# A change to a kernel

A Trainium2 kernel in raw Bass. Each change is traced through the code before it is run; then its result is given, and at the end why.

## The inputs

From the reference program:

~~~python
kernel_name = 'mk_conv_attn_hybrid_d2_conv_nchw256_r4_91917a'
~~~

The reference program's inputs, by name, type and shape:

~~~text
x: float32 [32, 64, 32, 32]
L0_conv_info_w: float32 [16, 64]
L0_conv_info_b: float32 [16]
L0_conv_mask_w: float32 [16, 64]
L0_conv_mask_b: float32 [16]
L0_conv_out_w: float32 [64, 256]
L0_conv_out_b: float32 [64]
L1_attn_Wq: float32 [64, 64]
L1_attn_Wk: float32 [64, 64]
L1_attn_Wv: float32 [64, 64]
L1_attn_Wm: float32 [64, 64]
L1_attn_W1: float32 [128, 128]
L1_attn_W2: float32 [128, 64]
L1_attn_g1: float32 [64]
L1_attn_b1: float32 [64]
L1_attn_g2: float32 [64]
L1_attn_b2: float32 [64]
L1_ffn_gate_w: float32 [64, 8]
L1_ffn_gate_b: float32 [8]
L1_ffn_W1: float32 [8, 64, 128]
L1_ffn_b1: float32 [8, 128]
L1_ffn_W2: float32 [8, 128, 64]
L1_ffn_b2: float32 [8, 64]
~~~

## The kernel

This version passes the check below. Parts that the changes do not touch are left out, as marked.

~~~python
from contextlib import ExitStack
import numpy as np
import concourse.bass as bass
from concourse import mybir
F32 = mybir.dt.float32
F32R = mybir.dt.float32r
I32 = mybir.dt.int32
ALU = mybir.AluOpType
ACT = mybir.ActivationFunctionType
AX_X = mybir.AxisListType.X
P = 128
C = 64
IMGS = 32
T = 1024
PAIRS = IMGS // 2
G = 2
GROUPS = PAIRS // G
CH = 512
NCH = T // CH
TB = T // P
IC = 16
E = 8
# ... lines 23 to 27 left out
VW = P + 2
LN_EPS = 1e-5
# ... lines 30 to 41 left out
B_IM, B_OUT, G1, B1, G2, B2, B1E, B2E = 0, 1, 2, 3, 4, 5, 8, 16
NREP = 6
NSEL = 2 * EP
NORMS = 2 * TB
# ... lines 46 to 48 left out
SCHEDULE = [
# ... lines 50 to 55 left out
    ("norm_1.0", ""), ("weights_1", "Y"), ("features_1.0", ""), ("norm_1.1", "H"), ("features_1.1", ""),
    ("query.0", ""), ("query.1", "Y"), ("key.0", ""), ("key.1", "H"), ("key_value.0", ""),
    ("key_value.1", ""), ("kv_turn.0", ""), ("kv_turn.1", ""), ("kv_values.0", ""), ("kv_values.1", ""),
    ("denominator", "Y"), ("numerator.0", ""), ("numerator.1", ""), ("attended.0", ""), ("attended.1", ""),
    ("message.0", ""), ("message.1", ""), ("rstd_2", ""), ("norm_2.0", ""), ("norm_2.1", "HY"),
    ("features_2.0", ""), ("features_2.1", "H"), ("hidden_0.0", ""), ("hidden_0.1", ""), ("hidden_1.0", ""),
    ("hidden_1.1", ""), ("hidden_out.1", ""), ("hidden_out.0", "Y"), ("tokens_3.0", ""), ("tokens_3.1", ""),
    ("rstd_3", "HY"), ("norm_3.0", ""), ("norm_3.1", "H"), ("features_3.0", ""), ("features_3.1", "Y"),
# ... lines 64 to 71 stand in the diff
BATCHES = US // BATCH
ALL = "".join(steps for _, steps in SCHEDULE)
TAIL = "".join(steps for _, steps in SCHEDULE[:[name for name, _ in SCHEDULE].index("first_unit")])
assert ALL.count(FIRST) == ALL.count(SECOND) == BATCHES and TAIL.endswith(SECOND)
assert FIRST + FIRST not in ALL + ALL and SECOND + SECOND not in ALL + ALL
def build(nc, x, wpack, w1e, reps, out):
    xd = x.rearrange("(n two) c t -> n (two c) t", two=2)
    od = out.rearrange("(n two) c t -> n (two c) t", two=2)
    with ExitStack() as ctx:
        def sb(name, shape, dt=F32):
            return ctx.enter_context(nc.sbuf_tensor(name, shape, dt))
        def sem(name):
            return ctx.enter_context(nc.semaphore(name))
        def sems(name):
            return [sem(f"{name}{g}") for g in range(G)]
        W = sb("W", [P, NW])
        X = sb("X", [P, G, T])
        XB = sb("XB", [P, 2, G, T])
        XN = sb("XN", [P, G, T])
        T1 = sb("T1", [P, G, T])
        T2 = sb("T2", [P, G, T])
        BIG = sb("BIG", [P, G, 4, T])
        IM = sb("IM", [P, G, 2, CH], F32R)
        XF = sb("XF", [P, 2, G, T])
        CWB = sb("CWB", [P, G, E, T])
        RT = sb("RT", [P, G, 5 * P + NORMS])
        CWR = sb("CWR", [P, G, P])
        gates_hbm = nc.dram_tensor("gates_hbm", (G, 2 * E, T), F32).ap()
        KS = sb("KS", [P, G, NCH, 3, HEADS])
        SPREAD = sb("SPREAD", [P, 2, P])
        GWZ = sb("GWZ", [P, 3 * 2 * E])
        GB = sb("GB", [P, 1])
        SM = sb("SM", [P, 4, G, NORMS])
        H = sb("H", [P, 2, 2, CH])
        TM = sb("TM", [P, 2, CH])
        WMC = sb("WMC", [P, P])
        W2C = sb("W2C", [P, C])
        W1G = sb("W1G", [P, HID])
        BH = sb("BH", [P, 1])
        BT = sb("BT", [P, 1])
        BI = sb("BI", [P, 2, 2])
        W1E = sb("W1E", [P, E, HID])
        B2S = sb("B2S", [P, 2, EP])
        REP = sb("REP", [P, NREP, P], F32R)
        ST = sb("ST", [P, G, 32])
        def psum(name, columns):
            return ctx.enter_context(nc.psum_tensor(name, [P, columns], F32))
        R = [psum(f"R{s}", T) for s in range(G)]
        HP = [psum(f"HP{k}", 2 * CH) for k in range(BATCH)]
# ... lines 121 to 123 left out
        def w(name, rows=slice(0, P)):
            a, n = COLS[name]
            return W[rows, a:a + n]
        def col(k, rows=slice(0, P)):
            a = COLS["cols"][0] + k
            return W[rows, a:a + 1]
# ... lines 130 to 132 left out
        def half(c):
            return slice(c * CH, (c + 1) * CH)
        def crossed(c):
            return [(r, r ^ c) for r in range(2)]
        def quarter(c, h):
            return slice(c * CH + h * CH // 2, c * CH + (h + 1) * CH // 2)
        def token_blocks(c):
            return slice(c * TB // NCH, (c + 1) * TB // NCH)
        def img(k):
            return slice(k * C, (k + 1) * C)
        Q = [BIG[:, s, 0, :] for s in range(G)]
# ... lines 144 to 150 stand in the diff
        U = [[BIG[:, s, k, :] for k in range(2)] for s in range(G)]
        RZ = BIG[:, 0, 2, 0:CH // 2]
        LG = BIG[:, 1, 0, 0:T // 4]
        HA = [[BIG[:, s, 2 + k, :] for k in range(2)] for s in range(G)]
        HR = [BIG[:, k // 2, 2 * (k % 2), :].rearrange("p (k t) -> p k t", k=2) for k in range(FREE)]
        w_in = sem("w_in")
        r_in = sem("r_in")
        bi_in = sem("bi_in")
        e_in = sem("e_in")
        b_in = sem("b_in")
        act_prep = sem("act_prep")
# ... lines 162 to 167 stand in the diff
        gn_avg = sem("gn_avg")
        gn_var = sem("gn_var")
        gn_done = sem("gn_done")
        im_ps = sem("im_ps")
        im_act = sem("im_act")
        hl_high = sem("hl_high")
        hl_done = sem("hl_done")
        rep_ps = sems("rep_ps")
        ir_done = sems("ir_done")
        prod_done = sems("prod_done")
        oc_ps = sems("oc_ps")
        oc_act = sems("oc_act")
        x1_done = sems("x1_done")
        ln_ps = sems("ln_ps")
# ... lines 182 to 186 left out
        xs_done = sems("xs_done")
# ... lines 188 to 210 left out
        u_in = sems("u_in")
# ... lines 212 to 226 left out
        cwt_done = sem("cwt_done")
# ... lines 228 to 236 left out
        ones_set = sems("ones_set")
        dve_prep = sem("dve_prep")
        chain = sem("chain")
        router = sem("router")
# ... lines 241 to 243 left out
        BOTH = range(G)
# ... lines 245 to 248 left out
        def at(n, c):
            return (n - 1) * NCH + c + 1
        LAST = NCH - 1
# ... lines 252 to 261 left out
        def strip(kind, s, c):
            q = 2 * (s ^ kind) + c
            return slice(32 * q, 32 * q + 32)
        def gt(k):
            return RT[:, :, P * k:P * k + P]
        def rows(t):
# ... lines 268 to 270 left out
        def turn(a, b, c, par, parts):
            stages, started, left = {}, None, None
            if c is not None:
                ends, left = parts(None, c, 1 - par)
                stages["finish_1"] = ends.get("finish_1")
            if b is not None:
                ends, started = parts(None, b, par)
                stages["finish_0"] = ends.get("finish_0")
                routing, _ = parts(b, None, 1 - par)
                stages.update((name, routing.get(name)) for name in ROUTER)
# ... lines 281 to 287 stand in the diff
                    stages[name]()
                if name == "first_unit":
                    left, at_step = started, {FIRST: 0, SECOND: 0}
                for step in steps:
                    if left:
                        left(step, at_step[step])
                    at_step[step] += 1
        def turns(eng, parts, apart=0):
            turn(0, None, None, 0, parts)
            turn(1, 0, None, 1, parts)
            for i in range(GROUPS // 2 - 1 - apart):
                turn(i * 2 + 2, i * 2 + 1, i * 2, 0, parts)
                turn(i * 2 + 3, i * 2 + 2, i * 2 + 1, 1, parts)
            for a in range(GROUPS - 2 * apart, GROUPS):
# ... lines 302 to 307 stand in the diff
            return isinstance(a, int) and a == 0
        block = ctx.enter_context(nc.Block())
        @block.sync
        def _(sp):
            for s in range(G):
                sp.dma_start(X[:, s, :], xd[s]).then_inc(x_in[s], 16)
            sp.dma_start(W[:, :], wpack).then_inc(w_in, 16)
# ... lines 315 to 317 left out
            im_bias = wpack[:, COLS["cols"][0] + B_IM:COLS["cols"][0] + B_IM + 2]
            for q in range(4):
                there = slice(32 * q, 32 * q + 32)
                sp.dma_start(by_image(raw_reps)[there, :, 0, :], rep[0:32, :, 0, :]).then_inc(r_in, 16)
                sp.dma_start(by_image(raw_reps)[there, :, 1:3, :], rep[32:64, :, 1:3, :]).then_inc(r_in, 16)
# ... lines 323 to 328 stand in the diff
            for i, (s, c) in enumerate(PIECES):
                for r, k in crossed(c):
                    n = HEADS // 2
                    for h in range(2):
                        at_head = 32 * i + HEADS * h + n * r
                        sp.dma_start(SPREAD[at_head:at_head + n, h, :], heads[n * k:n * k + n, :]).then_inc(h_in, 16)
# ... lines 335 to 340 left out
            for i in range(P // E):
                sp.dma_start(GB[E * i:E * i + E, :], gb).then_inc(gb_in, 16)
            masks = COLS["headmask"][0]
            swaps = COLS["ident"][0]
            sp.wait_ge(prep_done, 1)
            for r, k in crossed(1):
                sp.dma_start(HM2[img(r), P:2 * P], wpack[img(k), masks:masks + P]).then_inc(swap_in, 16)
                sp.dma_start(SWAP[img(r), :], wpack[img(k), swaps:swaps + P]).then_inc(swap_in, 16)
            def parts(a, b, par):
                def attention_input(slots):
                    for s in slots:
                        sp.wait_ge(num_ps[s], at(a + 1, LAST))
# ... lines 353 to 365 stand in the diff
                    spread(0)
                def spread(s):
                    for signal, experts in ((cw_first[s], slice(0, 2)), (cw_rest[s], slice(2, E))):
                        for k in range(2):
                            rows = gates_hbm[s, E * k:E * k + E, :][experts]
                            sp.dma_start(CWB[img(k), s, experts, :],
                                         rows.unsqueeze(0).broadcast_to([C, experts.stop - experts.start, T]))\
                                .then_inc(signal, 16)
                def last_weights():
                    if exists(a - 1):
                        sp.wait_ge(comb_done, a * US)
                    spread(1)
                def store(s):
                    sp.wait_ge(acc_done, b * US + (s + 1) * CH_UNITS)
                    sp.dma_start(od[b * G + s], XB[:, 1 - par, s, :]).then_inc(out_done[s], 16)
                return {**slotwise("features_1", next_input), **slotwise("message", attention_input), "gate_rows": gate_weights,
                        "weights_1": last_weights, "finish_0": lambda: store(0), "finish_1": lambda: store(1)}, lambda step, m: None
            turns(sp, parts, apart=1)
            for s in range(G):
                sp.wait_ge(out_done[s], GROUPS * 16)
        @block.tensor
        def _(pe):
            mm = nc.tensor.matmul
            pe.wait_ge(w_in, 16)
            mm(YP[0][:, 0:P], w("wm_t"), w("center"), start=True, stop=True)
# ... lines 391 to 405 stand in the diff
                    if n == 0 and starting(a):
                        pe.wait_ge(prep_done, 1)
                        pe.wait_ge(act_prep, 2)
# ... lines 409 to 415 stand in the diff
                        else:
                            pe.wait_ge(prod_done[s], at(a * 4 + (n + 1) // 3 + n // 3, LAST))
# ... lines 418 to 424 stand in the diff
                    for s, c in pieces(slots):
# ... lines 426 to 433 stand in the diff
                def tokens(s, c, src):
                    for j in blocks(c):
                        last = nc.tensor.transpose(R[s][:, P * j:P * j + P], src[:, s, P * j:P * j + P], w("ident"))
                    return last
# ... lines 438 to 444 stand in the diff
                        for j in blocks(c):
                            last = nc.tensor.transpose(R[s][:, P * j:P * j + P], V[s][:, j, 0:P], w("ident"))
                        last.then_inc(ln_back[s], 1)
                def features(k, slots):
                    for s, c in pieces(slots):
                        pe.wait_ge(ln_tok[s], at(a * LNS + k, c))
                        tokens(s, c, T1).then_inc(ln_back[s], 1)
                def query(slots):
                    for s in slots:
                        pe.wait_ge(xb_part[s], at(a + 1, LAST))
                        for c in range(NCH):
                            for r, k in crossed(c):
                                last = mm(R[s][img(k), half(c)], w("wq", img(r))[:, img(r)], XN[img(r), s, half(c)],
                                          start=True, stop=True)
                            last.then_inc(qk_ps[s], 1)
                def by_token(s, c, src, weights):
                    for j in blocks(c):
                        last = mm(R[s][:, P * j:P * j + P], src[:, s, P * j:P * j + P], weights,
                                  start=True, stop=True)
                    return last
                def key(slots):
                    for s, c in pieces(slots):
                        pe.wait_ge(qk_done[s], at(a * 2 + 1, c))
                        by_token(s, c, XN, w("wk")).then_inc(qk_ps[s], 1)
                def key_value(slots):
                    for s in slots:
                        pe.wait_ge(qk_done[s], at(a * 2 + 2, LAST))
                        pe.wait_ge(ones_set[s], a + 1)
                        for j in range(TB):
                            last = mm(R[s][:, 0:VW], K[s][:, P * j:P * j + P], V[s][:, j, :],
                                      start=(j == 0), stop=(j == TB - 1))
                        last.then_inc(kv_ps[s], 1)
                def kv_turn(slots):
# ... lines 478 to 484 left out
                def kv_values(slots):
                    for s in slots:
                        pe.wait_ge(kvt_done[s], a + 1)
                        for c in range(NCH):
                            last = mm(R[s][:, P * c:P * c + P], KXT[:, s, C * c:C * c + P], w("wv"), start=True, stop=True)
                        last.then_inc(kvm_ps[s], 1)
                def denominator():
                    for s in range(G):
                        pe.wait_ge(ks_done[s], at(a + 1, LAST))
                    for h in range(2):
                        for i, (s, c) in enumerate(PIECES):
                            last = mm(R[G - 1][32 * i:32 * i + 32, CH:CH + CH // 2],
# ... lines 497 to 499 left out
                def numerator(slots):
                    for s in slots:
# ... lines 502 to 504 left out
                        for c in range(NCH):
                            for r, k in crossed(c):
                                last = mm(R[s][img(k), half(c)], KVM[img(r), s, c, img(k)], Q[s][img(r), half(c)],
                                          start=True, stop=True)
                            last.then_inc(num_ps[s], 1)
                def attended(slots):
# ... lines 511 to 513 left out
                    for s, c in pieces(slots):
                        i = PIECES.index((s, c))
                        rows = slice(32 * i, 32 * i + 32)
                        pe.wait_ge(num_done[s], at(a + 1, c))
                        for h in range(2):
                            last = mm(R[s][:, quarter(c, h)], SPREAD[rows, h, :], RZ[rows, :], start=True, stop=True)
                        last.then_inc(rz_ps[s], 1)
                def message(slots):
# ... lines 522 to 533 left out
                def hidden_out(slots):
                    for s, c in pieces(slots):
                        pe.wait_ge(h_done[s], at(a * 2 + 2, c))
                        for k in range(2):
                            last = mm(R[s][img(k), half(c)], W2C[:, :], HA[s][k][:, half(c)],
                                      start=True, stop=True)
                        last.then_inc(y2_ps[s], 1)
                def tokens_3(slots):
                    for s, c in pieces(slots):
                        pe.wait_ge(y2_done[s], at(a + 1, c))
                        tokens(s, c, T1).then_inc(ln_ps[s], 1)
                def centre_4(slots):
                    for s, c in pieces(slots):
                        pe.wait_ge(x2_done[s], at(a + 1, c))
                        by_token(s, c, XB[:, par, :, :], w("center")).then_inc(ln_ps[s], 1)
                def gates():
                    for s in range(G):
                        pe.wait_ge(xf_done[s], at(a + 1, LAST))
                    for part in range(2):
                        for s in range(G):
                            for h in range(2):
                                strip = 32 * (2 * s + h)
                                tokens_4 = XF[:, par, s, :].rearrange("p (q r t) -> p r q t", r=4, t=P)[:, 2 * h + part, :, :]
                                last = mm(R[0][strip:strip + 32, 0:T // 4], GWZ[:, 2 * E * (1 - part):2 * E * (3 - part)], tokens_4,
                                          start=(part == 0), stop=(part == 1))
                    last.then_inc(gate_ps, 1)
                def gate_tokens():
                    pe.wait_ge(lg_copied, a + 1)
                    for q in range(2):
                        last = nc.tensor.transpose(R[1][:, CH + P * q:CH + P * q + P], LG[:, P * q:P * q + P], w("ident"))
                    last.then_inc(lgt_ps, 1)
                def gate_rows():
                    pe.wait_ge(cw_done, a + 1)
                    if exists(a + 1):
                        pe.wait_ge(im_act, nth(a + 2, G - 1))
                    for s in range(G):
                        last = nc.tensor.transpose(R[s][:, 0:P], RT[:, s, 0:P], w("ident"))
                    last.then_inc(cwt_ps, 1)
                def first_layers(m):
                    for u in batch(m):
# ... lines 574 to 579 stand in the diff
                            pe.wait_ge(gelu_done, b * US + u + 1 - BATCH)
                        elif u >= BATCH or exists(b - 1):
                            pe.wait_ge(comb_done, b * US + u + 1 - BATCH)
                        for k in range(2):
                            last = mm(HP[u % BATCH][:, half(k)], W1E[img(k), e, :], XF[img(k), 1 - par, s, half(c)],
                                      start=True, stop=True)
                        last.then_inc(l1_ps, 1)
                def second_layers(m):
                    for u in batch(m):
                        s, e, c = unit(u)
                        pe.wait_ge(gelu_done, b * US + u + 1)
                        if last_group(b):
                            if u < FREE:
                                pe.wait_ge(cwt_done, b + 1)
                            else:
                                pe.wait_ge(comb_done, b * US + u + 1 - FREE)
                        for k in range(2):
                            last = mm(sums_of(b, u)[img(k), :], w("w2e")[:, C * e:C * e + C], activated(b, u)[:, k, :],
                                      start=True, stop=True)
                        last.then_inc(y_ps, 1)
# ... lines 600 to 621 left out
            turns(pe, parts)
        @block.scalar
        def _(act):
            f = nc.scalar.activation
            act.wait_ge(r_in, 128)
            f(REP[:, :, :], raw_reps.rearrange("p (n c) -> p n c", c=P), ACT.Copy).then_inc(act_prep, 1)
            act.wait_ge(bi_in, 128)
# ... lines 629 to 647 stand in the diff
                        f(T2[:, s, half(c)], R[s][:, half(c)], ACT.Square).then_inc(ln_sq[s], 1)
# ... lines 649 to 654 stand in the diff
                        f(XB[:, par, s, half(c)], R[s][:, half(c)], ACT.Identity, bias=col(B2)).then_inc(xb_part[s], 1)
                def message_norm(slots):
                    for s, c in pieces(slots):
                        act.wait_ge(ln_back[s], at(a * LNS + 2, c))
                        f(U[s][0][C:P, half(c)], R[s][img(0), half(c)], ACT.Copy)
                        f(U[s][1][C:P, half(c)], R[s][img(1), half(c)], ACT.Copy).then_inc(msg_norm[s], 1)
                def features_4(slots):
                    copy_out(ln_back, a * LNS + 4, XF[:, par, :, :], xf_done, slots)
                def copy_out(ready, n, dst, done, slots):
                    for s, c in pieces(slots):
                        act.wait_ge(ready[s], at(n, c))
                        f(dst[:, s, half(c)], R[s][:, half(c)], ACT.Copy).then_inc(done[s], 1)
                def exponential(n, slots):
                    for s, c in pieces(slots):
                        act.wait_ge(qk_ps[s], at(a * 2 + n, c))
                        f(T1[:, s, half(c)], R[s][:, half(c)], ACT.Exp).then_inc(qk_exp[s], 1)
                def kv_turn(slots):
# ... lines 672 to 675 left out
                def numerator(slots):
                    for s, c in pieces(slots):
                        act.wait_ge(num_ps[s], at(a + 1, c))
                        f(T1[:, s, half(c)], R[s][:, half(c)], ACT.Copy).then_inc(num_done[s], 1)
                def hidden(k, slots):
                    for s, c in pieces(slots):
                        act.wait_ge(h_ps[s], at(a * 2 + k + 1, c))
                        f(HA[s][k][:, half(c)], R[s][:, half(c)], ACT.Relu, bias=BH[:, :]).then_inc(h_done[s], 1)
# ... lines 684 to 716 left out
            turns(act, parts)
        @block.gpsimd
        def _(pool):
            nc.gpsimd.memset(KS[:, :, :, :, :], 0.0)
            nc.gpsimd.memset(SPREAD[:, :, :], 0.0).then_inc(pads_set, 1)
            def parts(a, b, par):
# ... lines 723 to 729 stand in the diff
                        s, e, c = unit(u)
                        pool.wait_ge(comb_done, b * US + u + 1)
                        acc = XB[:, 1 - par, s, half(c)]
                        nc.gpsimd.tensor_tensor(acc, TM[:, u % BATCH, :], acc, ALU.add).then_inc(acc_done, 1)
                def expert(step, m):
                    if step == SECOND:
                        sums(m)
                return slotwise("features_1", residual), expert
            turns(pool, parts)
# ... lines 739 to 744 stand in the diff
                dve.wait_ge(prep_pe, 1)
                v.tensor_copy(WMC[:, :], YP[0][:, 0:P]).then_inc(dve_prep, 1)
                v.tensor_copy(W2C[:, :], YP[0][:, P:P + C]).then_inc(dve_prep, 1)
                v.tensor_copy(BH[:, :], YP[0][:, P + C:P + C + 1]).then_inc(dve_prep, 1)
                v.memset(GWZ[:, :], 0.0).then_inc(dve_prep, 1)
                dve.wait_ge(dve_prep, 5)
                dve.wait_ge(pads_set, 1)
                v.tensor_copy(GWZ[:, 2 * E:4 * E], w("gw")).then_inc(dve_prep, 1)
# ... lines 753 to 767 stand in the diff
                    link(v.tensor_scalar(y.bitcast(I32), hz.bitcast(I32), -0.5, RSQRT_GUESS, ALU.mult, ALU.add))
                    link(v.tensor_tensor(hy, hz, y, ALU.mult))
                    for last in (False, False, True):
                        link(v.tensor_tensor(t, hy, y, ALU.mult))
                        if not last:
                            count(v.scalar_tensor_tensor(out=hy, in0=t, scalar=-1.5, in1=hy, op0=ALU.add, op1=ALU.mult))
# ... lines 774 to 782 stand in the diff
                        v.memset(ST[:, s, 31:32], 0.0)
                        v.bn_aggr(ST[:, s, 12:14], ST[:, s, 0:12]).then_inc(gn_stat, 1)
                    if starting(a):
                        prepare()
                def group_stats():
# ... lines 788 to 829 stand in the diff
                    return slice(c * NORMS // NCH, (c + 1) * NORMS // NCH)
# ... lines 831 to 836 stand in the diff
                    for s in slots:
                        dve.wait_ge(ln_stat[s], at(a * LNS + k, LAST))
                    link(v.tensor_scalar(SM[:, 1, span, :], SM[:, 0, span, :], 0.5 / C, 0.5 * LN_EPS,
                                         ALU.mult, ALU.add))
                    rsqrt(NORMS, slots)
                def scale_values(s):
                    for c in range(NCH):
                        v.tensor_tensor(V[s][:, token_blocks(c), 0:P].rearrange("p j (k c) -> p j k c", c=C),
                                        R[s][:, half(c)].rearrange("p (j k c) -> p j k c", k=2, c=C),
                                        SM[:, 3, s, some_norms(c)].rearrange("p (j k) -> p j k", k=2).unsqueeze(3)
                                        .broadcast_to([P, TB // NCH, 2, C]), ALU.mult).then_inc(ln_tok[s], 1)
                def scale(s):
                    for c in range(NCH):
                        v.tensor_tensor(norms(T1[:, s, half(c)]), norms(R[s][:, half(c)]),
                                        SM[:, 3, s, some_norms(c)].unsqueeze(2)
                                        .broadcast_to([P, NORMS // NCH, C]), ALU.mult).then_inc(ln_tok[s], 1)
                def elu_plus_one(n, dst, slots):
                    for s, c in pieces(slots):
                        dve.wait_ge(qk_exp[s], at(a * 2 + n, c))
                        v.tensor_scalar(T1[:, s, half(c)], T1[:, s, half(c)], 1.0, None, ALU.min).then_inc(qk_min[s], 1)
                    for s, c in pieces(slots):
                        dve.wait_ge(qk_min[s], at(a * 2 + n, c))
                        v.scalar_tensor_tensor(out=dst[s][:, half(c)], in0=R[s][:, half(c)], scalar=0.0, in1=T1[:, s, half(c)],
                                               op0=ALU.max, op1=ALU.add).then_inc(qk_done[s], 1)
                def key_value(slots):
# ... lines 862 to 865 left out
                def key_sums(s, c, sums):
                    v.tensor_scalar(KS[:, s, c, 1, :], w("headmask").rearrange("p (h d) -> p h d", d=HD)[:, :, 0], sums, None, ALU.mult).then_inc(ks_done[s], 1)
                def kv_turn(slots):
# ... lines 869 to 871 left out
                def kv_values(slots):
# ... lines 873 to 878 left out
                def denominator():
# ... lines 880 to 883 left out
                def attended(slots):
# ... lines 885 to 888 left out
                def features_3(slots):
# ... lines 890 to 907 left out
                def gates():
# ... lines 909 to 913 left out
                    for s in range(G):
                        dve.wait_ge(lg_best, nth(a + 1, s))
                        v.tensor_tensor(RT[:, s, 0:P].rearrange("p (q r e) -> p q r e", q=2, e=E), logits[s],
                                        largest[s].unsqueeze(3).broadcast_to([P, 2, TB, E]), ALU.subtract).then_inc(lg_shifted, 1)
# ... lines 918 to 922 left out
                def choose_2():
# ... lines 924 to 930 left out
                    for s in range(G):
                        for k in range(2):
                            ins = v.tensor_tensor(
                                RT[:, s, k * C:k * C + C].rearrange("p (e j) -> p j e", e=E),
                                RT[:, s, 2 * P:3 * P].rearrange("p (j k e) -> p j k e", k=2, e=E)[:, :, k, :],
                                best[:, s, :].rearrange("p (j k) -> p j k", k=2)[:, :, k].unsqueeze(2)
# ... lines 937 to 943 stand in the diff
                            dve.wait_ge(cw_out, a * 16 * G)
                        ins = v.tensor_copy(CWR[:, s, :], R[s][:, 0:P])
                    ins.then_inc(cwt_done, 1)
                def combine(m):
                    for u in batch(m):
# ... lines 949 to 951 left out
                        if u >= BATCH or exists(b - 1):
                            dve.wait_ge(acc_done, b * US + u + 1 - BATCH)
# ... lines 954 to 956 left out
                        v.scalar_tensor_tensor(out=TM[:, u % BATCH, :], in0=sums_of(b, u), scalar=B2S[:, e % 2, e // 2:e // 2 + 1],
                                               in1=CWB[:, s, e, half(c)], op0=ALU.add, op1=ALU.mult).then_inc(comb_done, 1)
# ... lines 959 to 980 left out
def kernel(**inputs):
# ... lines 982 to 985 left out
    def put(name, a, rows=0, at=0):
# ... lines 987 to 989 left out
    info, mask, ow = f("L0_conv_info_w"), f("L0_conv_mask_w"), f("L0_conv_out_w")
# ... lines 991 to 1029 left out
        for part in range(2):
# ... lines 1031 to 1045 left out
~~~

## The check

Each version is built for the chip and then run in the instruction-level simulator with its race detector on. The run must end, and the outputs must be finite and agree with the reference within bounds. A version can fail by a data race, a semaphore race, a deadlock, NaN or inf, wrong values, a read of memory that it has not written, or a refusal by the build. The simulator fills memory that was never written with NaN and refuses most reads of bytes that still belong to an earlier tile.

## Change 1, to the kernel above

~~~diff
--- before.py
+++ after.py
@@ -64,8 +64,24 @@
     ("centre_4.0", ""), ("centre_4.1", "H"), ("rstd_4", ""), ("norm_4.0", ""), ("norm_4.1", "Y"),
     ("features_4.0", ""), ("features_4.1", ""), ("finish_0", ""),
 ]
-CHAIN_STEPS = 11 * (1 + sum(name.startswith("rstd") for name, _ in SCHEDULE))
-ROUTER_STEPS = 13
+CONVOLUTION = ("channel_stats", "group_stats", "group_norm", "info_mask_0", "info_mask_1") + tuple(
+    f"{stage}.{s}" for stage in ("info_0", "low_0", "high_0", "info_1", "low_1", "high_1", "conv_out") for s in range(G))
+EARLY = 1
+OPENING = [
+    "channel_stats", "group_stats", "group_norm", "info_mask_0", "info_mask_1",
+    "info_0.0", "info_0.1", "low_0.0", "low_0.1", "high_0.0", "high_0.1", "info_1.0", "info_1.1",
+    "low_1.0", "low_1.1", "high_1.0", "high_1.1", "conv_out.0", "conv_out.1",
+    "next channel_stats", "centre_1.0", "centre_1.1", "next group_stats", "rstd_1", "norm_1.0", "norm_1.1",
+    "next group_norm", "features_1.0", "features_1.1", "next info_mask_0", "next info_mask_1", "query.0", "query.1",
+    "key.0", "key.1", "next info_0.0", "next info_0.1", "key_value.0", "key_value.1", "kv_turn.0", "kv_turn.1",
+    "kv_values.0", "kv_values.1", "denominator", "next low_0.0", "next low_0.1", "numerator.0", "numerator.1",
+    "attended.0", "attended.1", "message.0", "message.1", "next high_0.0", "next high_0.1", "rstd_2",
+    "norm_2.0", "norm_2.1", "next info_1.0", "next info_1.1", "features_2.0", "features_2.1",
+    "hidden_0.0", "hidden_0.1", "hidden_1.0", "hidden_1.1", "next low_1.0", "next low_1.1", "hidden_out.0", "hidden_out.1",
+    "tokens_3.0", "tokens_3.1", "next high_1.0", "next high_1.1", "rstd_3", "norm_3.0", "norm_3.1",
+    "features_3.0", "features_3.1", "next conv_out.0", "centre_4.0", "centre_4.1", "next conv_out.1", "rstd_4",
+    "norm_4.0", "norm_4.1", "features_4.0", "features_4.1",
+]
 ROUTER = ("gates", "gate_tokens", "gate_exp", "choose_1", "choose_2", "gate_rows", "weights_1")
 FIRST, SECOND = "H", "Y"
 BATCH = 2
@@ -144,7 +160,6 @@
         K = [BIG[:, s, 1, :] for s in range(G)]
         V = [BIG[:, s, 2:4, :].rearrange("p a t -> p (a t)")[:, 0:TB * VW].rearrange("p (j c) -> p j c", c=VW)
              for s in range(G)]
-        IMF = T1[:, :, 0:CH]
         KVM = T1[:, :, CH:CH + NCH * P].rearrange("p g (n c) -> p g n c", n=NCH)
         KX = T1[:, :, 0:P + 1]
         KXT = T1[:, :, 2 * P:4 * P]
@@ -162,6 +177,7 @@
         prep_pe = sem("prep_pe")
         prep_done = sem("prep_done")
         x_in = sems("x_in")
+        early_in = sems("early_in")
         gn_part = sem("gn_part")
         gn_stat = sem("gn_stat")
         gn_dev = sem("gn_dev")
@@ -281,7 +297,16 @@
             if a is not None:
                 dense, _ = parts(a, None, par)
                 stages.update((name, f) for name, f in dense.items()
-                              if name not in ROUTER and not name.startswith("finish"))
+                              if name not in ROUTER and not name.startswith("finish")
+                              and not (a == EARLY and name in CONVOLUTION))
+            if a == 0:
+                ahead, _ = parts(EARLY, None, 1 - par)
+                for name in OPENING:
+                    first, _, rest = name.partition(" ")
+                    stage = ahead.get(rest) if rest else stages.get(name)
+                    if stage:
+                        stage()
+                return
             at_step = {step: BATCHES - TAIL.count(step) for step in (FIRST, SECOND)}
             for name, steps in SCHEDULE:
                 if stages.get(name):
@@ -302,6 +327,10 @@
                 turn(a, a - 1, a - 2, a % 2, parts)
             turn(None, GROUPS - 1, GROUPS - 2, 0, parts)
             turn(None, None, GROUPS - 1, 1, parts)
+        def convolution_buffers(a):
+            if a == EARLY:
+                return XF[:, 1, :, :], CWB[:, :, 0, :], CWB[:, :, 1, :], CWB[:, :, 2, :], CWB[:, :, 3:7, :], HP
+            return X, XN, T1, T2, BIG, R
         def exists(g):
             return not isinstance(g, int) or 0 <= g < GROUPS
         def starting(a):
@@ -323,6 +352,8 @@
             for q in range(4):
                 for kind in range(2):
                     sp.dma_start(BI[32 * q:32 * q + 32, kind, :], im_bias[32 * kind:32 * kind + 32, :]).then_inc(bi_in, 16)
+            for s in range(G):
+                sp.dma_start(XF[:, 1, s, :], xd[EARLY * G + s]).then_inc(early_in[s], 16)
             sp.dma_start(W1E[:, :, :], w1e.rearrange("p (e h) -> p e h", h=HID)).then_inc(e_in, 16)
             heads = wpack[:, COLS["headmask"][0]:COLS["headmask"][0] + P].rearrange("(h d) c -> h d c", d=HD)[:, 0, :]
             sp.wait_ge(pads_set, 1)
@@ -353,13 +384,16 @@
                         for k in range(2):
                             sp.dma_start(U[s][k][0:C, :], XN[img(k), s, :]).then_inc(u_in[s], 16)
                 def next_input(slots):
-                    if isinstance(a, int) and a == GROUPS - 1:
+                    if a == 0 or a == GROUPS - 1:
                         return
                     for s in slots:
-                        sp.wait_ge(xs_done[s], a + 1)
+                        sp.wait_ge(xs_done[s], a)
                         sp.dma_start(X[:, s, :], xd[a * G + G + s]).then_inc(x_in[s], 16)
                 def gate_weights():
                     sp.wait_ge(cwt_done, a + 1)
+                    if a == 0:
+                        for s in range(G):
+                            sp.wait_ge(x1_done[s], at(EARLY + 1, LAST))
                     for s in range(G):
                         sp.dma_start(gates_hbm[s].rearrange("r (j t) -> (r j) t", t=P), CWR[:, s, :]).then_inc(cw_out, 16)
                     sp.wait_ge(cw_out, (a + 1) * 16 * G)
@@ -391,15 +425,16 @@
             mm(YP[0][:, P:P + C], w("w2_t"), w("center")[:, 0:C], start=True, stop=True)
             mm(YP[0][:, P + C:P + C + 1], w("w1"), col(B1), start=True, stop=True).then_inc(prep_pe, 1)
             def parts(a, b, par):
+                Xa, XNa, T1a, T2a, BIGa, Ra = convolution_buffers(a)
                 def group_stats():
                     for s in range(G):
                         pe.wait_ge(gn_stat, nth(a + 1, s))
-                        mm(R[s][:, 0:2], w("pairavg"), ST[:, s, 12:14], start=True, stop=True).then_inc(gn_avg, 1)
+                        mm(Ra[s][:, 0:2], w("pairavg"), ST[:, s, 12:14], start=True, stop=True).then_inc(gn_avg, 1)
                 def info_mask(s):
                     pe.wait_ge(gn_done, nth(a + 1, s))
                     for kind in range(2):
                         for c in range(NCH):
-                            last = mm(R[s][strip(kind, s, c), 0:CH], w("wim")[:, 32 * kind:32 * kind + 32], XN[:, s, half(c)],
+                            last = mm(Ra[s][strip(kind, s, c), 0:CH], w("wim")[:, 32 * kind:32 * kind + 32], XNa[:, s, half(c)],
                                       start=True, stop=True)
                     last.then_inc(im_ps, 1)
                 def replicate(n, slots):
@@ -409,7 +444,7 @@
                     for s in slots:
                         if n == 0:
                             pe.wait_ge(hl_done, nth(a + 1, s))
-                            if exists(a - 1):
+                            if exists(a - 1) and a != EARLY:
                                 pe.wait_ge(cwt_done, a)
                         elif n % 3 == 1:
                             pe.wait_ge(ir_done[s], at(a * 2 + n // 3 + 1, LAST))
@@ -418,7 +453,7 @@
                         for part in range(2):
                             for c in range(NCH):
                                 rows = strip(1 if n % 3 else 0, s, c)
-                                last = mm(R[s][:, half(c)], REP[rows, n, :], IM[rows, s, part, :], start=(part == 0), stop=(part == 1))
+                                last = mm(Ra[s][:, half(c)], REP[rows, n, :], IM[rows, s, part, :], start=(part == 0), stop=(part == 1))
                                 if part == 1:
                                     last.then_inc(rep_ps[s], 1)
                 def conv_out(slots):
@@ -426,8 +461,8 @@
                         pe.wait_ge(prod_done[s], at(a * 4 + 4, c))
                         for h in range(2):
                             for k in range(2):
-                                last = mm(R[s][img(k), half(c)], w("ow")[:, C * h:C * h + C],
-                                          BIG[:, s, 2 * k + h, half(c)], start=(h == 0), stop=(h == 1))
+                                last = mm(Ra[s][img(k), half(c)], w("ow")[:, C * h:C * h + C],
+                                          BIGa[:, s, 2 * k + h, half(c)], start=(h == 0), stop=(h == 1))
                         last.then_inc(oc_ps[s], 1)
                 def blocks(c):
                     return range(c * TB // NCH, (c + 1) * TB // NCH)
@@ -438,7 +473,9 @@
                 def centre_1(slots):
                     for s, c in pieces(slots):
                         pe.wait_ge(x1_done[s], at(a + 1, c))
-                        by_token(s, c, X, w("center")).then_inc(ln_ps[s], 1)
+                        if a == EARLY:
+                            pe.wait_ge(cwt_done, a)
+                        by_token(s, c, Xa, w("center")).then_inc(ln_ps[s], 1)
                 def features_1(slots):
                     for s, c in pieces(slots):
                         pe.wait_ge(ln_tok[s], at(a * LNS + 1, c))
@@ -574,6 +611,8 @@
                         s, e, c = unit(u)
                         if u == 0 and starting(b):
                             pe.wait_ge(e_in, 16)
+                        if u < BATCH and starting(b):
+                            pe.wait_ge(oc_act[u], at(EARLY + 1, LAST))
                         if u % CH_UNITS == 0:
                             pe.wait_ge(xf_done[s], at(b + 1, LAST))
                         if last_group(b) and u >= BATCH:
@@ -629,19 +668,20 @@
             f(BT[:, :], BI[:, 1, 0:1], ACT.Copy, scale=0.5).then_inc(act_prep, 1)
             act.wait_ge(act_prep, 2)
             def parts(a, b, par):
+                Xa, XNa, T1a, T2a, BIGa, Ra = convolution_buffers(a)
                 def info_mask(s):
                     act.wait_ge(im_ps, nth(a + 1, s))
                     info, mask = img(s), img(1 - s)
-                    f(IMF[info, s, :], R[s][info, 0:CH], ACT.Relu, bias=BI[info, 0, 0:1])
-                    f(IMF[mask, s, :], R[s][mask, 0:CH], ACT.Tanh, bias=BT[mask, :], scale=0.5).then_inc(im_act, 1)
+                    f(T1a[info, s, 0:CH], Ra[s][info, 0:CH], ACT.Relu, bias=BI[info, 0, 0:1])
+                    f(T1a[mask, s, 0:CH], Ra[s][mask, 0:CH], ACT.Tanh, bias=BT[mask, :], scale=0.5).then_inc(im_act, 1)
                 def info(k, slots):
                     for s, c in pieces(slots):
                         act.wait_ge(rep_ps[s], at(a * NREP + 3 * k + 1, c))
-                        f(T2[:, s, half(c)], R[s][:, half(c)], ACT.Copy).then_inc(ir_done[s], 1)
+                        f(T2a[:, s, half(c)], Ra[s][:, half(c)], ACT.Copy).then_inc(ir_done[s], 1)
                 def conv_out(slots):
                     for s, c in pieces(slots):
                         act.wait_ge(oc_ps[s], at(a + 1, c))
-                        f(T1[:, s, half(c)], R[s][:, half(c)], ACT.Relu, bias=col(B_OUT), scale=0.5).then_inc(oc_act[s], 1)
+                        f(T1a[:, s, half(c)], Ra[s][:, half(c)], ACT.Relu, bias=col(B_OUT), scale=0.5).then_inc(oc_act[s], 1)
                 def square(k, slots):
                     for s, c in pieces(slots):
                         act.wait_ge(ln_ps[s], at(a * LNS + k, c))
@@ -649,6 +689,8 @@
                 def features_1(slots):
                     for s, c in pieces(slots):
                         act.wait_ge(ln_back[s], at(a * LNS + 1, c))
+                        if a == EARLY:
+                            act.wait_ge(u_in[s], a * 32)
                         f(XN[:, s, half(c)], R[s][:, half(c)], ACT.Copy)
                         if c == 0 and exists(a - 2):
                             act.wait_ge(out_done[s], a * 16 - 16)
@@ -723,7 +765,8 @@
                 def residual(slots):
                     for s in slots:
                         pool.wait_ge(xb_part[s], at(a + 1, LAST))
-                        nc.gpsimd.tensor_tensor(XB[:, par, s, :], XB[:, par, s, :], X[:, s, :], ALU.add)\
+                        source = convolution_buffers(a)[0]
+                        nc.gpsimd.tensor_tensor(XB[:, par, s, :], XB[:, par, s, :], source[:, s, :], ALU.add)\
                             .then_inc(xs_done[s], 1)
                 def sums(m):
                     for u in batch(m):
@@ -739,6 +782,7 @@
         @block.vector
         def _(dve):
             v = nc.vector
+            steps = {chain: 0, router: 0}
             def prepare():
                 dve.wait_ge(w_in, 16)
                 v.tensor_scalar(W1G[:, :], w("w1"), col(G1), None, ALU.mult).then_inc(dve_prep, 1)
@@ -753,15 +797,15 @@
                 dve.wait_ge(dve_prep, 6)
                 v.memset(ST[:, 0, 30:31], 0.0).then_inc(prep_done, 1)
             def parts(a, b, par):
-                steps = {chain: 0, router: 0}
+                Xa, XNa, T1a, T2a, BIGa, Ra = convolution_buffers(a)
                 def count(ins, signal=chain):
                     steps[signal] += 1
                     ins.then_inc(signal, 1)
-                def link(ins, signal=chain, per_group=CHAIN_STEPS):
+                def link(ins, signal=chain):
                     count(ins, signal)
-                    dve.wait_ge(signal, a * per_group + steps[signal])
+                    dve.wait_ge(signal, steps[signal])
                 def router_link(ins):
-                    link(ins, router, ROUTER_STEPS)
+                    link(ins, router)
                 def rsqrt(n, slots):
                     span = slice(slots[0], slots[-1] + 1)
                     hy, hz, t, y = (SM[:, k, span, 0:n] for k in range(4))
@@ -774,9 +818,12 @@
                         link(v.scalar_tensor_tensor(out=y, in0=t, scalar=-1.5, in1=y, op0=ALU.add, op1=ALU.mult))
                 def channel_stats():
                     for s in range(G):
-                        dve.wait_ge(x_in[s], a * 16 + 16)
+                        if a == EARLY:
+                            dve.wait_ge(early_in[s], 16)
+                        else:
+                            dve.wait_ge(x_in[s], max(a, 1) * 16)
                         for c in range(NCH):
-                            ins = v.bn_stats(ST[:, s, 6 * c:6 * c + 6], X[:, s, half(c)])
+                            ins = v.bn_stats(ST[:, s, 6 * c:6 * c + 6], Xa[:, s, half(c)])
                         ins.then_inc(gn_part, 1)
                     for s in range(G):
                         dve.wait_ge(gn_part, nth(a + 1, s))
@@ -788,42 +835,44 @@
                     for s in range(G):
                         dve.wait_ge(gn_avg, nth(a + 1, s))
                         dve.wait_ge(gn_stat, nth(a + 1, s))
-                        v.tensor_tensor(ST[:, s, 14:15], ST[:, s, 12:13], R[s][:, 0:1], ALU.subtract)\
+                        v.tensor_tensor(ST[:, s, 14:15], ST[:, s, 12:13], Ra[s][:, 0:1], ALU.subtract)\
                             .then_inc(gn_dev, 1)
                     for s in range(G):
                         dve.wait_ge(gn_dev, nth(a + 1, s))
                         v.scalar_tensor_tensor(out=SM[:, 0, s, 0:1], in0=ST[:, s, 14:15], scalar=ST[:, s, 14:15],
-                                               in1=R[s][:, 1:2], op0=ALU.mult, op1=ALU.add).then_inc(gn_var, 1)
+                                               in1=Ra[s][:, 1:2], op0=ALU.mult, op1=ALU.add).then_inc(gn_var, 1)
                     dve.wait_ge(gn_var, nth(a + 1, G - 1))
                     link(v.tensor_scalar(SM[:, 1, :, 0:1], SM[:, 0, :, 0:1], LN_EPS, 0.5, ALU.add, ALU.mult))
                     rsqrt(1, BOTH)
                 def group_norm():
                     for s in range(G):
-                        if exists(a - 1):
+                        if exists(a - 1) and a != EARLY:
                             dve.wait_ge(u_in[s], a * 32)
-                        v.tensor_scalar(XN[:, s, :], X[:, s, :], R[s][:, 0:1], SM[:, 3, s, 0:1],
+                        v.tensor_scalar(XNa[:, s, :], Xa[:, s, :], Ra[s][:, 0:1], SM[:, 3, s, 0:1],
                                         ALU.subtract, ALU.mult).then_inc(gn_done, 1)
                 def info_mask(s):
                     dve.wait_ge(im_act, nth(a + 1, s))
                     high = IM[:, s, 0, :]
-                    v.tensor_copy(high, IMF[:, s, :]).then_inc(hl_high, 1)
+                    v.tensor_copy(high, T1a[:, s, 0:CH]).then_inc(hl_high, 1)
                     dve.wait_ge(hl_high, nth(a + 1, s))
-                    v.tensor_tensor(IM[:, s, 1, :], IMF[:, s, :], high.bitcast(F32), ALU.subtract).then_inc(hl_done, 1)
+                    v.tensor_tensor(IM[:, s, 1, :], T1a[:, s, 0:CH], high.bitcast(F32), ALU.subtract).then_inc(hl_done, 1)
                 def product(k, h, slots):
                     for s, c in pieces(slots):
                         if h == 0:
                             dve.wait_ge(ir_done[s], at(a * 2 + k + 1, c))
                         dve.wait_ge(rep_ps[s], at(a * NREP + 3 * k + h + 2, c))
-                        v.scalar_tensor_tensor(out=BIG[:, s, 2 * k + h, half(c)], in0=R[s][:, half(c)], scalar=1.0,
-                                               in1=T2[:, s, half(c)], op0=ALU.add, op1=ALU.mult)\
+                        v.scalar_tensor_tensor(out=BIGa[:, s, 2 * k + h, half(c)], in0=Ra[s][:, half(c)], scalar=1.0,
+                                               in1=T2a[:, s, half(c)], op0=ALU.add, op1=ALU.mult)\
                             .then_inc(prod_done[s], 1)
                 def conv_out(slots):
                     for s, c in pieces(slots):
                         dve.wait_ge(oc_act[s], at(a + 1, c))
-                        v.tensor_tensor(X[:, s, half(c)], X[:, s, half(c)], T1[:, s, half(c)], ALU.add)\
+                        v.tensor_tensor(Xa[:, s, half(c)], Xa[:, s, half(c)], T1a[:, s, half(c)], ALU.add)\
                             .then_inc(x1_done[s], 1)
-                        if c == LAST:
-                            v.memset(V[s][:, :, P:VW], 1.0).then_inc(ones_set[s], 1)
+                        if c == LAST and a != EARLY:
+                            set_ones(s)
+                def set_ones(s):
+                    v.memset(V[s][:, :, P:VW], 1.0).then_inc(ones_set[s], 1)
                 def norms(t):
                     return t.rearrange("p (n c) -> p n c", c=C)
                 def some_norms(c):
@@ -831,6 +880,8 @@
                 def squares(k, slots):
                     for s, c in pieces(slots):
                         dve.wait_ge(ln_sq[s], at(a * LNS + k, c))
+                        if k == 1 and c == 0 and a == EARLY:
+                            set_ones(s)
                         v.reduce_sum(SM[:, 0, s, some_norms(c)], norms(T2[:, s, half(c)]), AX_X).then_inc(ln_stat[s], 1)
                 def rstd(k, slots):
                     span = slice(slots[0], slots[-1] + 1)
@@ -937,7 +988,6 @@
                                 .broadcast_to([P, TB, E]), ALU.mult)
                     ins.then_inc(cw_done, 1)
                 def gate_rows():
-                    assert steps[router] == ROUTER_STEPS
                     dve.wait_ge(cwt_ps, a + 1)
                     for s in range(G):
                         if exists(a - 1):
~~~

### Trace

1. The hunks in order.
 - Constants: `CHAIN_STEPS` and `ROUTER_STEPS` go; `CONVOLUTION`, `EARLY = 1` and `OPENING` come in.
 - `IMF` goes; uses become `T1a[..., 0:CH]`. `early_in` adds two semaphores.
 - `turn`: group 1's convolution stages leave turn 1 and run inside turn 0, interleaved with group 0.
 - `convolution_buffers`: group 1 uses XF[:,1], CWB experts 0, 1, 2 and 3:7, and PSUM HP.
 - sync: early load into XF[:,1]; `next_input` skips a == 0 and waits `xs_done >= a`; `gate_weights` at a == 0 waits for `x1_done`.
 - tensor: `Ra`, `XNa`, `BIGa`; for group 1 the `cwt_done` wait moves from replicate to `centre_1`; `first_layers` waits on `oc_act`.
 - scalar: `T1a`, `T2a`, `Ra`; `features_1` waits on `u_in` for group 1.
 - gpsimd: the residual takes its source from `convolution_buffers`.
 - vector: step counts are shared per engine; x_in thresholds, `set_ones` and the u_in wait change.

2. Shapes. CWB[:, :, 0, :] is [P, G, T], like XN. CWB[:, :, 3:7, :] is [P, G, 4, T], like BIG, and `BIGa[:, s, 2*k+h, half(c)]` indexes 0 to 3. HP is a list of BATCH = 2 tensors of 1024 fp32 columns, matching R. `Xa[:, s, half(c)]` is an AP indexed again, and the old `IMF` and `KVM` did the same. With a = None, `convolution_buffers(None)` returns the defaults. Nothing here is illegal. The sources remain F32.

3. Does a symbolic a occur? `turns` uses a Python `range`, and the left-out lines may hold a loop variant, since `isinstance(a, int)` appears. `for i in range(GROUPS // 2 - 1 - apart)` passes `i*2+2`, an int in this loop; GROUPS = 16/2 = 8. Without apart: turns 2..7, then a in range(8, 8) is empty. With apart = 1: i = 0, 1 gives turns 2..5, then a = 6, 7. All are ints.

4. Input loads. Is X loaded for the right groups? Initially x_in = 16 with group 0. `next_input` at a = 0 returns. At a = 1 it waits `xs_done >= 1`, group 0's residual having read X, and loads xd[1*2+2+s], group 2. x_in becomes 32, and group 2 waits max(2,1)*16 = 32. At a = 6 it loads group 7: 16 + 6*16 = 112 = 7*16. At a = 7 it returns. Group 0 waits 16. The a = 1 load is ordered behind group 0's residual, the last read of X, and group 1's residual reads XF[:,1]. The counts fit.

5. par for XF. `turn(0,...,0)` has par 0 and the ahead call has 1-par = 1. Group 1's dense turn has par 1, so `features_4` writes XF[:, 1], the bytes that hold group 1's x1. Is residual(1) done reading before that? `features_4` copies R after norm_4, centre_4, x2_done and earlier stages, and the message path needs XB with the residual added. `x2_done` is made from XB after the residual; the wait on `xs_done` is in left-out lines, as for the original XB read. centre_1 of group 1 reads Xa before the ln chain. The order follows through the chain.

6. Turn 0 in the old form ran `SCHEDULE` with `left` None and `at_step` starting at `BATCHES - TAIL.count`; the new `return` skips that. Does `left = started` matter? It is local and turn 0 has b None, so `started` was None. Skipping is harmless.

7. Does OPENING hold every stage? Dense stages in the printed SCHEDULE from norm_1.0 on are all in OPENING. `rstd_1` and `centre_1` are present, and the centre_4 and rstd_4 group too. "gate" stages belong to b. The first SCHEDULE lines are left out, but CONVOLUTION names match the printed functions (`info`, `conv_out`, `group_norm`). Stage lookup uses `.get`, so a name absent on an engine is passed over.

8. Counters. `gn_part`, `gn_stat`, `gn_avg`, `gn_var`, `gn_done`, `im_ps`, `im_act`, `hl_*` are single semaphores using `nth(a+1, s)`. In OPENING "next channel_stats" comes after all group 0 convolution stages, so thresholds for a = 1 follow a = 0's on each producer engine. rep_ps at a*6+n: group 0's reach 12, then group 1's. prod_done reaches at(4, LAST) = 8 before group 1.

9. Is ST or SM shared between the interleaved groups? ST[:, s, 0:14] is written by next channel_stats after conv_out of group 0. SM[:, 0..3, s, 0:1] is written by "next group_stats" and then by rstd_1 for group 0, and read by "next group_norm" as SM[:, 3, s, 0:1].
 - OPENING order: "centre_1.0", "centre_1.1", "next group_stats", "rstd_1", "norm_1.0", "norm_1.1", "next group_norm".
 - `next group_stats` runs `rsqrt(1, BOTH)`, leaving the group 1 rstd in SM[:, 3, s, 0:1].
 - `rstd_1` then runs `rsqrt(NORMS, slots)` with y = SM[:, 3, span, 0:NORMS], which covers column 0. Group norm of group 1 would then scale by group 0's token-norm rstd.

10. Could the order differ, or SM be avoided? Are the squares sums in SM[:, 0] also hit? `squares` writes SM[:, 0, s, some_norms(c)], whose c = 0 slice contains column 0. Its stage is probably "centre_1" on the vector engine: `squares` waits ln_sq, which comes from the square of centre_1's product, and centre_1 is the only stage before rstd_1 that supplies it. If it runs in centre_1, then next group_stats overwrites SM[:, 0, s, 0:1] before rstd_1 reads it. The mapping line is left out, though the function `squares(k, slots)` has slots and `rstd` is a separate function.

11. Does anything restore column 0? The printed `rstd` ends with the read `SM[:, 0, span, :]` into SM[:, 1], 0.5/C scale, then rsqrt(NORMS). The printed `group_norm` reads `SM[:, 3, s, 0:1]` with no copy. SM is [P, 4, G, NORMS], NORMS = 16, with no spare column and no per-group dimension. `rsqrt` takes `SM[:, k, span, 0:n]` in both. The schedule of the vector queue is program order, and rstd_1 sits between the writer and the reader whatever the slot split. So the overwrite is certain unless the vector engine's table names `rstd_1` otherwise; lines before SCHEDULE's norm_1.0 are hidden, but OPENING spells the name and "rstd_2".."rstd_4" are the same family.

12. Is the overwrite also a race? All writers and readers named are vector instructions. `link` waits after each write, e.g. `dve.wait_ge(signal, steps[signal])` with steps cumulative across groups, so RAW is ordered. Group_stats' last link completes before rstd_1 starts. The final y of rstd_1 completes before group_norm. WAR against norm_1's read of SM is ordered as before. The detector has nothing here; the damage is to values.

13. Size of the damage. Group 1's group norm multiplies by what `rstd_1` leaves in column 0 instead of the per-channel-partition rstd. The error enters sigmoid and relu. For group 0, one column of norms in 16 takes group 1's statistics: SM[:, 0] should be a sum of 64 squares, about 64, times 0.5/C, so the rstd is wrong for tokens 0..127 of one image in each slot. That is finite and gross, if squares runs in centre_1.

14. PSUM and R[s][:, 0:1] for group 1: Ra = HP, so group 0's R use does not disturb the averages between next group_stats and next group_norm. `first_layers` waits `oc_act[u] >= at(2, LAST)` = 4, covering HP[u]'s last read by scalar.

15. XN, T1 and CWB. CWB 0:7 is filled by the spread DMA after `x1_done >= 4`, after the last T1a read. Spread comes after `cw_out`. `ones_set` for group 1: V lives in BIG; squares k == 1 of group 1 sets it, after product and before scale_values; group 0's HA lies there, and PE's cwt_done wait at centre_1 of group 1 follows group 0's LG use and the HA reads. `u_in` for group 1 waits at 32 before the scalar XN write, and group_norm's no longer touches XN. Does IM get overwritten early? "next info_mask" writes IM after group 0's high_1 replicate was read, since prod_done gates conv_out.

16. Semaphores. Two more are taken; the total cannot be formed. Router steps: the old per-group count 13 becomes cumulative and equal. The chain count 11*(1+4) = 55 per group is now interleaved and cumulative, consistent because one `steps` dict serves all `parts`.

17. Weighing: no race, deadlock or uninitialised read shows in the printed lines. The certain fault is SM column 0: `rstd_1` of group 0 overwrites SM[:, 3, s, 0:1] between group 1's `group_stats` and `group_norm`, and group 1's statistics may also land in group 0's squares. Both are ordered and finite, so the forecast is wrong values at the output comparison.

Verdict before the run: it gives wrong values (chance of passing: 6 in 100).

### Result

The version failed with a data race.

~~~text
RaceCondition: Single-core race (core 0)
READ(X) without proper synchronization with prior op WRITE(X) that updates x_in0 to 48, but this READ only waited on x_in0 >= 32. The prior op is SDMA packets on HWDGE queue of SP (qSPDynamicHW) engines 0,1,2,3,4,5,6,7,8,9,10,11,12,13,14,15 (#94 on engine 0).
Prior Instruction I-164 :  SP DMACopy wait:S[xs_done0]>=2 out=[dt.float32@X_set:[[2048, 128], [1, 1024]]] in=[dt.float32@x_set+786432:[[1024, 128], [1, 1024]]] queue=qSPDynamicHW mode=Copy oob_is_err=True cce_op=AluOpType.bypass single_packet=False ant_dge_precooked=True  update:S[x_in0]+=16
Current Instruction I-8387 : DVE TensorTensor wait:S[oc_act0]>=5 out=[dt.float32@X_set:[[2048, 128], [1, 512]]] in=[dt.float32@X_set:[[2048, 128], [1, 512]], dt.float32@T1_set:[[2048, 128], [1, 512]]] op=AluOpType.add  update:S[x1_done0]++1
~~~

## Trying a fix

The DMA I-164 waits for `xs_done0` >= 2 and raises `x_in0` to 48: `next_input` at a = 2, loading group 3 into X. The DVE add I-8387 waits for `oc_act0` >= 5, so it belongs to group 2 and needs only `x_in0` >= 32. `residual` counts every group, group 1 included although its source is XF. Thus `xs_done` 2 marks group 1's residual and 3 marks group 2's, the last read of X. The changed `sp.wait_ge(xs_done[s], a)` is one short from a = 2 on; `a + 1` supplies the order, also at a = 1. Step 9 names a second fault: `rstd_1` and `squares` share SM column 0 with group 1's statistics. `next group_stats` and `next group_norm` have to precede `centre_1`, with the scale's read finished before SM is reused.

~~~diff
--- before.py
+++ after.py
@@ -72,6 +72,6 @@
     "info_0.0", "info_0.1", "low_0.0", "low_0.1", "high_0.0", "high_0.1", "info_1.0", "info_1.1",
     "low_1.0", "low_1.1", "high_1.0", "high_1.1", "conv_out.0", "conv_out.1",
-    "next channel_stats", "centre_1.0", "centre_1.1", "next group_stats", "rstd_1", "norm_1.0", "norm_1.1",
-    "next group_norm", "features_1.0", "features_1.1", "next info_mask_0", "next info_mask_1", "query.0", "query.1",
+    "next channel_stats", "next group_stats", "next group_norm", "centre_1.0", "centre_1.1", "rstd_1", "norm_1.0", "norm_1.1",
+    "features_1.0", "features_1.1", "next info_mask_0", "next info_mask_1", "query.0", "query.1",
     "key.0", "key.1", "next info_0.0", "next info_0.1", "key_value.0", "key_value.1", "kv_turn.0", "kv_turn.1",
     "kv_values.0", "kv_values.1", "denominator", "next low_0.0", "next low_0.1", "numerator.0", "numerator.1",
@@ -388,5 +388,5 @@
                         return
                     for s in slots:
-                        sp.wait_ge(xs_done[s], a)
+                        sp.wait_ge(xs_done[s], a + 1)
                         sp.dma_start(X[:, s, :], xd[a * G + G + s]).then_inc(x_in[s], 16)
                 def gate_weights():
@@ -851,4 +851,6 @@
                         v.tensor_scalar(XNa[:, s, :], Xa[:, s, :], Ra[s][:, 0:1], SM[:, 3, s, 0:1],
                                         ALU.subtract, ALU.mult).then_inc(gn_done, 1)
+                    if a == EARLY:
+                        dve.wait_ge(gn_done, nth(a + 1, G - 1))
                 def info_mask(s):
                     dve.wait_ge(im_act, nth(a + 1, s))
~~~

Each load of X now follows the residual of the group that X holds, and group 1's residual needs no new X, so the wait cannot close a cycle. Group 1's statistics are consumed before `squares` or `rstd_1` touches SM, and HP keeps the averages until then. The tensor engine needs only `channel_stats` before the moved stage. The remaining risk is a buffer lifetime or a stage mapping in left-out lines, such as a use of CWB or HP. Chance of passing: 80 in 100.

The patched version passed the check.

The run confirms that the three hunks together pass; none was tested alone, and the patched version was not run on a chip. The patch cures the race but orders more than needed: at a = 1 group 2's load also waits for group 1's residual, which reads XF, so that overlap is given up. "have to precede `centre_1`" is too strong: separate storage for the group statistics would serve. That `squares` runs in `centre_1` rests on a left-out mapping.

## Why change 1 failed

When a buffer's last reader runs on another engine, a refill has to be ordered after the last reader of its present contents, by a wait for that reader's count or for something that follows it. Group a's residual brings `xs_done[s]` to a + 1, and before the change the wait for a + 1 protected X. The value a is enough only at a = 1, where X still holds group 0.

By the Trainium skill's page on DMA, only the issuing sequencer waits before a DMA. The waits printed ahead of this load on the sync queue (among them `cwt_done`, `cw_out`, `comb_done`) do not wait for group 2's `conv_out` or residual: on a chip group 3 could replace group 2's data before those read X. How often it would is not run.

The trace in hindsight. Step 4 went wrong. It tested `next_input` at a = 1, then jumped to a = 6 and a = 7, where it counted only `x_in`, and closed with "The counts fit." It assumed that a threshold right for a = 1 holds for later trips.

One middle trip, a = 2, shows the fault, and the removed line with `a + 1` stood in the same hunk. Step 17's "no race, deadlock or uninitialised read shows in the printed lines" falls with it.

Steps 9 to 11 named a different fault, the shared column 0 of SM. By the printed vector order, `rstd_1` does overwrite `SM[:, 3, s, 0:1]` before "next group_norm" reads it. Its effect on the outputs was never run alone: the race was reported first, and the patched version moves the reader ahead of `rstd_1`.

To carry over. When one iteration of a loop moves to another buffer but its semaphore still counts every iteration, work out the refill wait for the exceptional trip and for the first ordinary trip after it. A wait lowered for the exception may release the ordinary ones one step early.
